# A change to a kernel

A Trainium2 kernel in raw Bass. Each change is traced through the code before it is run; then its result is given, and at the end why.

## The inputs

From the reference program:

~~~python
kernel_name = 'mk_gnn_preln_d4_gnn_r64_570b59'
~~~

The reference program's inputs, by name, type and shape:

~~~text
x: float32 [100000, 64]
src: int32 [25000]
dst: int32 [25000]
edge_attr_32: float32 [25000, 32]
L0_gnn_W_msg_w: float32 [64, 160]
L0_gnn_W_msg_b: float32 [64]
L0_gnn_W_w: float32 [128, 160]
L0_gnn_W_b: float32 [128]
L0_gnn_a: float32 [128, 1]
L1_gnn_fc_w: float32 [64, 64]
L1_gnn_fc_b: float32 [64]
L2_gnn_W1: float32 [64, 64]
L2_gnn_b1: float32 [64]
L2_gnn_W2: float32 [64, 64]
L2_gnn_b2: float32 [64]
L3_gnn_W1: float32 [64, 64]
L3_gnn_b1: float32 [64]
L3_gnn_W2: float32 [64, 64]
L3_gnn_b2: float32 [64]
~~~

## The kernel

This version passes the check below. Parts that the changes do not touch are left out, as marked.

~~~python
from contextlib import ExitStack
from functools import partial
import concourse.bass as bass
from concourse import mybir
from concourse.alu_op_type import AluOpType as ALU
F32 = mybir.dt.float32
F16 = mybir.dt.float16
I32 = mybir.dt.int32
U8 = mybir.dt.uint8
ACT = mybir.ActivationFunctionType
AX = mybir.AxisListType
P = 128
# ... lines 13 to 23 left out
GP = 4
GROUPS = -(-HQ // GP)
W = GP * P
# ... lines 27 to 77 left out
def pairs_of(g):
    return min(GP, HQ - g * GP)
# ... lines 80 to 138 left out
        D.update(rows=[a[0:P, :] for a in D["slots"]], local=[a[P:2 * P, :] for a in D["slots"]])
        K = dict(nc=nc, A=A, out=out, bank=bank, C=C, D=D, sb=sb)
        with ExitStack() as early:
            C.update(
                wm_s=sb("wm_s", [P, P], F32, early), wm_d=sb("wm_d", [P, P], F32, early),
                wm_e=sb("wm_e", [F, P], F32, early), v_s=sb("v_s", [P, 2], F32, early),
                v_d=sb("v_d", [P, 2], F32, early), v_e=sb("v_e", [F, 2], F32, early), c0=sb("c0", [P, 1], F32, early),
                bmsg=sb("bmsg", [P, 1], F32, early), dst=sb("dst_i", [P, TILES], I32, early),
                k_last=sb("k_last", [P, 256], F32, early), k_nl=sb("k_nl", [P, 256], F32, early),
                k_nprod=sb("k_nprod", [P, 256], F32, early), k_logit=sb("k_logit", [P, 256], F32, early))
            with ExitStack() as ctx:
                hist = index_phase(K, ctx)
                front_phase(K, hist)
            softmax_phase(K)
        main_phase(K)
def blocks(tile_, rows_):
    return [tile_[h * rows_:h * rows_ + rows_, h * F:h * F + F] for h in range(2)]
def by_tile(a, h):
    return a.rearrange("p (c j h) -> p j h c", j=2, h=2)[:, :, h, :]
def index_phase(K, outer):
    nc, A, C, D, bank = K["nc"], K["A"], K["C"], K["D"], K["bank"]
    H = dict(
        io=K["sb"]("iota_f16", [P, LO], F16, outer),
        shi=K["sb"]("shi", [P, TILES], F32, outer), slo=K["sb"]("slo", [P, TILES], F32, outer),
        dhi=K["sb"]("dhi", [P, TILES], F32, outer), dlo=K["sb"]("dlo", [P, TILES], F32, outer),
        w1=K["sb"]("w1", [P, TILES], F32, outer), w2=K["sb"]("w2", [P, TILES], F32, outer),
        xin=K["sb"]("xin", [P, XRING, 2 * W], F32, outer))
    held = Phase(nc)
    H["landed"] = sems(nc, held, "fr", f"xs_in:{XRING} xd_in:{XRING}")
    H["held"] = held.phase_sems
    with Phase(nc) as ctx:
        def sb(name, shape, dt=F32):
            return ctx.enter_context(nc.sbuf_tensor(name, shape, dt))
        ed = sb("ed_i", [P, 4, 256], I32)
        ef0, ef = sb("ed_f0", [P, 4, 256]), sb("ed_f", [P, 4, 256])
        turn_rows = sb("turn_rows", [P, P])
        scat_k, cnt, inv2 = sb("scat_k", [P, 256]), sb("cnt_k", [P, 256]), sb("inv2_k", [P, 256])
        same8 = sb("same8", [P, 256], U8)
        io = sb("io_i", [P, LO], I32)
        tn = sb("tn_i", [P, TILES], I32)
        pn = sb("pn_i", [P, 1], I32)
        own_i = sb("own_row_i", [P, TILES], I32)
        tnf = sb("tn_f", [P, TILES])
        pnf = sb("pn_f", [P, 1])
        first_i = sb("first_i", [P, 2, FIRST], I32)
        mid_i, mid = sb("mid_i", [P, 2], I32), sb("mid_f", [P, 2])
        crossp = sb("cross_p", [P, 1])
        hl = sb("hl_i", [P, 2, TILES], I32)
        tf = sb("tf", [P, 5, TILES])
        root = sb("root", [P, 2, TILES])
        ones = sb("ones", [P, 256])
        carry = sb("carry", [1, P])
        carry_col = sb("carry_col", [P, 1])
        wm, ww = sb("wm2", [F, 2, P]), sb("ww2", [P, 2, P])
        wm_e, ww_e = sb("wm_e2", [F, F]), sb("ww_e2", [P, F])
        wb = sb("wb", [P, 1])
        a_col = sb("a_col", [P, 1])
        a_rep = sb("a_rep", [P, P])
        fcw = sb("fcw2", [F, 2, F])
# ... lines 198 to 204 stand in the diff
            def _(v):
                n = [0]
                def link(ins):
                    n[0] += 1
                    ins.then_inc(s["v"], 1)
                    v.wait_ge(s["v"], n[0])
                v.memset(ed[:, 0:2, :], N)
                v.memset(ed[:, 2:4, :], -1).then_inc(s["cleared"], 1)
                v.memset(C["wconv"][:, :, :], 0.0)
                v.memset(C["brow"][:, :], 0.0).then_inc(s["cleared"], 1)
                link(v.memset(C["eps"][:, :], EPS))
                link(v.memset(ones[:, :], 1.0))
                link(v.memset(C["k_logit"][:, :], 0.0))
                link(v.memset(half[:, :], 0.0))
                link(v.memset(C["center"][:, :], 0.0))
                link(v.memset(C["mean"][:, :], 0.0))
                for a in (C["fc"], C["wm_s"], C["wm_d"], C["wm_e"], C["v_s"], C["v_d"], C["v_e"]):
                    link(v.memset(a[:, :], 0.0))
                for i in range(2):
                    link(v.memset(C["center"][i * F:i * F + F, i * F:i * F + F], -1.0 / F))
                    link(v.memset(C["mean"][i * F:i * F + F, i * F:i * F + F], 1.0 / F))
                    link(v.memset(half[i * F:i * F + F, i:i + 1], 1.0))
                v.wait_ge(s["pool"], 8)
                link(v.tensor_copy(turn_rows[0:64, :], C["ident"][0:64, :]))
                link(v.tensor_tensor(C["center"][:, :], C["center"][:, :], C["ident"][:, :], ALU.add))
                link(v.tensor_copy(H["io"][:, :], io[:, :]))
                link(v.tensor_copy(tnf[:, :], tn[:, :]))
                link(v.tensor_copy(pnf[:, :], pn[:, :]))
                link(v.tensor_copy(C["own"][:, :], own_i[:, :]))
                v.wait_ge(s["named"], 6 * 16)
                link(v.tensor_copy(ef0[0:64, 0:2, :], ed[0:64, 0:2, :]))
                link(v.tensor_copy(ef0[64:P, 0:2, :], ed[64:P, 0:2, ::-1]))
                mark["cast ends"] = n[0]
                v.wait_ge(s["pe"], 1)
                link(v.tensor_copy(ef[:, 0:2, :].rearrange("p a c -> p (a c)"), bank[0][:, :]))
                mark["ends"] = n[0]
                v.wait_ge(s["loaded"], NE * 16)
                link(v.tensor_copy(ef0[0:64, 2:4, :], ed[0:64, 2:4, :]))
                link(v.tensor_copy(ef0[64:P, 2:4, :], ed[64:P, 2:4, ::-1]))
                mark["cast"] = n[0]
                def columns(i):
                    got = bank[2 + i][:, 0:256].rearrange("p (j h c) -> p j h c", j=2, h=2)
                    link(v.tensor_copy(by_tile(tf[:, i, :], 0), got[:, :, 0, 0:ROWS]))
                    link(v.tensor_copy(by_tile(tf[:, i, :], 1), got[:, :, 1, 0:ROWS]))
                v.wait_ge(s["pe"], 2)
                for i, clipped in enumerate((C["src"], C["dst"])):
                    columns(i)
                    link(v.tensor_scalar(clipped[:, :], tf[:, i, :], float(N - 1), None, ALU.min))
                mark["columns"] = n[0]
                v.wait_ge(s["pe"], 3)
                link(v.tensor_copy(ef[:, 2:4, :].rearrange("p a c -> p (a c)"), bank[1][:, :]))
                same, last, nl = C["k_same"], C["k_last"], C["k_nl"]
                link(v.tensor_tensor(same[:, :], ef[:, 1, :], ef[:, 2, :], ALU.is_equal))
                link(v.tensor_copy(same8[:, :], same[:, :]))
                mark["same"] = n[0]
                link(v.tensor_tensor(last[:, :], ef[:, 1, :], ef[:, 3, :], ALU.not_equal))
                link(v.tensor_scalar(nl[:, :], last[:, :], -1.0, 1.0, ALU.mult, ALU.add))
                link(v.tensor_scalar(scat_k[:, :], last[:, :], -2.0 * N, 2.0 * N, ALU.mult, ALU.add))
                link(v.tensor_tensor(scat_k[:, :], scat_k[:, :], ef[:, 1, :], ALU.add))
# ... lines 264 to 295 left out
                for i, (hi, lo) in enumerate(((H["shi"], H["slo"]), (H["dhi"], H["dlo"]))):
# ... lines 297 to 301 left out
                link(v.scalar_tensor_tensor(C["look"][:, :], H["shi"][:, :], float(LO), H["slo"][:, :], ALU.mult, ALU.add))
                link(v.tensor_copy(C["scat"][:, :], tf[:, 2, :]))
                link(v.tensor_tensor(H["w1"][:, :], tf[:, 3, :], tnf[:, :], ALU.mult))
                link(v.tensor_scalar(H["w2"][:, :], tf[:, 3, :], pnf[:, 0:1], None, ALU.mult))
                link(v.tensor_scalar(H["dhi"][:, :], H["dhi"][:, :], -1.0, None, ALU.mult))
# ... lines 307 to 322 left out
            @block.gpsimd
            def _(g):
# ... lines 325 to 337 left out
                for target in range(2):
                    for q in range(FIRST):
                        fetch_node_rows(g, A, C, H, 2 * GP * target + 2 * q, first_i[:, target, q:q + 1])
                g.wait_ge(s["v"], mark["columns"])
                for i in range(EARLY):
                    if i >= 4 * GP or i % 2 == 1:
                        fetch_node_rows(g, A, C, H, i)
            @block.sync
            def _(sp):
                def load(dst_ap, src_ap, sem=s["weights"]):
                    sp.dma_start(dst_ap, src_ap).then_inc(sem, 16)
                def rows_of(a, lo, hi):
                    return a[lo:hi].rearrange("(p c) -> p c", c=256)
                def row_of(a, lo, hi):
                    return a[lo:hi].rearrange("(p c) -> p c", p=1)
                for i, name in enumerate(("src", "dst")):
                    sp.dma_start(first_i[:, i, :], A[name][0:FIRST * P].rearrange("(q p) -> p q", p=P),
                                 allow_slow_non_contiguous=True).then_inc(s["first"], 16)
                sp.wait_ge(s["cleared"], 1)
                full = HE + (ROWS - 1) * 256
                rest = E - full
                dst = A["dst"]
                for i, name in enumerate(("src", "dst")):
                    a = A[name]
                    load(ed[0:ROWS, i, :], rows_of(a, 0, HE), s["named"])
                    load(ed[64:KP - 1, i, :], rows_of(a, HE, full), s["named"])
                    load(ed[KP - 1:KP, i, 0:rest], row_of(a, full, E), s["named"])
                load(ed[0:1, 2, 1:256], row_of(dst, 0, 255), s["loaded"])
                load(ed[1:ROWS, 2, :], rows_of(dst, 255, HE - 1), s["loaded"])
                load(ed[64:KP - 1, 2, :], rows_of(dst, HE + 1, full + 1), s["loaded"])
                load(ed[KP - 1:KP, 2, 0:rest - 1], row_of(dst, full + 1, E), s["loaded"])
                load(ed[0:ROWS - 1, 3, :], rows_of(dst, 1, HE - 255), s["loaded"])
                load(ed[ROWS - 1:ROWS, 3, 0:255], row_of(dst, HE - 255, HE), s["loaded"])
                load(ed[64:KP - 1, 3, :], rows_of(dst, HE - 1, full - 1), s["loaded"])
                load(ed[KP - 1:KP, 3, 0:rest], row_of(dst, full - 1, E - 1), s["loaded"])
                load(mid_i[:, :], row_of(dst, HE - 1, HE + 1).broadcast_to([P, 2]), s["loaded"])
                sp.wait_ge(s["cleared"], 2)
                wc = ("L2_gnn_W1", "L2_gnn_W2", "L3_gnn_W1", "L3_gnn_W2")
                for i, name in enumerate(wc):
                    for part in blocks(C["wconv"][:, i, :], F):
                        load(part, A[name])
                bc = ("L2_gnn_b1", "L2_gnn_b2", "L3_gnn_b1", "L3_gnn_b2", "L1_gnn_fc_b")
                for i, name in enumerate(bc):
                    for h in range(2):
                        if i < 4:
                            load(C["bias"][h * F:h * F + F, i:i + 1], A[name].rearrange("(f o) -> f o", o=1))
                        else:
                            load(C["brow"][h:h + 1, h * F:h * F + F], A[name].rearrange("(o f) -> o f", o=1))
                for h in range(2):
                    load(C["bmsg"][h * F:h * F + F, :], A["L0_gnn_W_msg_b"].rearrange("(f o) -> f o", o=1))
                for tile_, tile_e, name in ((wm, wm_e, "L0_gnn_W_msg_w"), (ww, ww_e, "L0_gnn_W_w")):
                    for h in range(2):
                        load(tile_[:, 0, h * F:h * F + F], A[name][:, 0:F])
                        load(tile_[:, 1, h * F:h * F + F], A[name][:, F:2 * F])
                        load(tile_e[:, h * EF:h * EF + EF], A[name][:, 2 * F:160])
                for h in range(2):
                    load(fcw[:, h, :], A["L1_gnn_fc_w"])
                load(wb[:, :], A["L0_gnn_W_b"].rearrange("(f o) -> f o", o=1))
                load(a_col[:, :], A["L0_gnn_a"])
                sp.wait_ge(s["v"], mark["same"])
                for h in range(2):
                    load(D["same"][h:h + 1, :].rearrange("o (c k) -> (o c) k", k=256),
                         same8[64 * h:64 * h + ROWS, :], s["stored"])
                sp.wait_ge(s["v"], mark["factor"])
                for h in range(2):
                    load(D["f2"][h:h + 1, :].rearrange("o (c k) -> (o c) k", k=256),
                         inv2[64 * h:64 * h + ROWS, :], s["stored"])
                sp.wait_ge(s["stored"], 4 * 16)
                load(D["f2"][0:1, HE - 1:HE], C["f2"][P - 1:P, TILES - 2:TILES - 1], s["spread"])
                sp.wait_ge(s["spread"], 16)
            @block.tensor
            def _(pe):
                unit = C["ident"][0:KP, 0:KP]
                def columns(i, a):
                    for j in range(2):
                        last = pe.transpose(bank[2 + i][:, 128 * j:128 * j + KP], a[0:KP, 128 * j:128 * j + P], unit)
                    return last
                pe.wait_ge(s["v"], mark["cast ends"])
                pe.matmul(bank[0][:, :], turn_rows[:, :], ef0[:, 0:2, :].rearrange("p a c -> p (a c)"),
                          start=True, stop=True).then_inc(s["pe"], 1)
                pe.wait_ge(s["v"], mark["ends"])
                columns(0, ef[:, 0, :])
                columns(1, ef[:, 1, :]).then_inc(s["pe"], 1)
                pe.wait_ge(s["v"], mark["cast"])
                pe.matmul(bank[1][:, :], turn_rows[:, :], ef0[:, 2:4, :].rearrange("p a c -> p (a c)"),
                          start=True, stop=True).then_inc(s["pe"], 1)
                pe.wait_ge(s["v"], mark["scan"])
                pe.matmul(bank[0][0:1, 0:KP], C["k_prod"][0:KP, 255:256], unit, start=True, stop=True)
                pe.matmul(bank[0][0:1, 128:128 + KP], cnt[0:KP, 255:256], unit, start=True, stop=True)
                pe.matmul(bank[0][0:1, 256:256 + KP], C["k_nprod"][0:KP, 0:1], unit, start=True, stop=True) \
                    .then_inc(s["pe"], 1)
                pe.wait_ge(s["v"], mark["carry"])
                pe.matmul(bank[1][0:KP, 0:1], carry[0:1, 0:KP], ones[0:1, 0:1],
                          start=True, stop=True).then_inc(s["pe"], 1)
                pe.wait_ge(s["v"], mark["count"])
                columns(2, scat_k)
                columns(3, C["k_last"])
                columns(4, cnt).then_inc(s["pe"], 1)
                pe.wait_ge(s["v"], mark["a"])
                pe.wait_ge(s["weights"], NW * 16)
                small = C["ident"][0:F, 0:F]
                pe.transpose(bank[7][:, 0:F], wm[:, 0, 0:P], small)
                pe.transpose(bank[7][:, 64:128], wm[:, 1, 0:P], small)
                pe.transpose(bank[7][:, 128:192], fcw[:, :, :].rearrange("p a f -> p (a f)"), small)
                pe.transpose(bank[7][0:F, 192:256], wm_e[:, :], small)
                pe.matmul(bank[7][:, 256:257], ww[:, 0, 0:P], a_col[:, :], start=True, stop=True)
                pe.matmul(bank[7][:, 257:258], ww[:, 1, 0:P], a_col[:, :], start=True, stop=True)
                pe.matmul(bank[7][0:F, 258:259], ww_e[:, :], a_col[:, :], start=True, stop=True)
                pe.matmul(bank[7][:, 259:260], a_rep[:, :], wb[:, :], start=True, stop=True)
                pe.matmul(bank[7][0:2, 260:260 + P], half[:, :], C["mean"][:, :], start=True, stop=True) \
                    .then_inc(s["pe"], 1)
            @block.scalar
            def _(act):
                act.wait_ge(s["v"], mark["count"])
                act.activation(inv2[0:KP, :], inv2[0:KP, :], ACT.Sqrt).then_inc(s["act"], 1)
                act.wait_ge(s["v"], mark["degree"])
                act.activation(root[:, :, :], root[:, :, :], ACT.Sqrt).then_inc(s["act"], 1)
    return H
def limit(eng, name, rows_):
    reg = eng.alloc_register(name)
    eng.reg_mov(reg, rows_ - 1)
    return reg
def gather_tile(eng, dest, table, index):
    return eng.indirect_dma_start(out=dest, out_offset=None, in_=table,
                                  in_offset=bass.IndirectOffsetOnAxis(ap=index, axis=0))
def fetch_node_rows(eng, A, C, H, i, at=None):
    g = i // (4 * GP)
    k, w, m = g % XRING, pairs_of(g) * P, 2 * pairs_of(g)
    target, j = divmod(i - 4 * GP * g, m)
    t = 2 * GP * g + j
    index, sem = (C["dst"], H["landed"]["xd_in"][k]) if target else (C["src"], H["landed"]["xs_in"][k])
    gather_tile(eng, H["xin"][:, k, target * w + j * F:target * w + j * F + F], A["x"],
                index[:, t:t + 1] if at is None else at) \
        .then_inc(sem, 16)
def front_phase(K, H):
    nc, A, C, D, bank = K["nc"], K["A"], K["C"], K["D"], K["bank"]
    n, un = GROUPS, len(AHEAD) // 2
    R, RH, XR = 4, 16, XRING
    with Phase(nc) as ctx:
        ctx.phase_sems.extend(H["held"])
        def sb(name, shape, dt=F32):
            return ctx.enter_context(nc.sbuf_tensor(f"fr_{name}", shape, dt))
        s_hi, s_lo = sb("s_hi", [P, R, HI], F16), sb("s_lo", [P, R, LO], F16)
        d_h1, d_h2 = sb("d_h1", [P, RH, HI], F16), sb("d_h2", [P, RH, HI], F16)
        d_far = sb("d_far", [P, 2, HI], F16)
        d_lo = sb("d_lo", [P, R, LO], F16)
        tab, deg = sb("tab", [HI, 2, HALF, 2]), sb("deg", [HI, 2, HALF])
        xin = H["xin"]
        cent, square, hh = sb("cent", [P, 2 * W]), sb("square", [P, 2 * W]), sb("hh", [P, 2, 2 * W])
        var, lnv, rstd = (sb(a, [P, 16]) for a in ("var", "lnv", "rstd"))
        h1T, hdT, eT = sb("h1T", [P, W]), sb("hdT", [P, W]), sb("eT", [F, W])
        x2 = sb("x2", [P, 2, W])
        xu, ucent, usq = sb("xu", [P, 3, 2 * W]), sb("ucent", [P, 2 * W]), sb("usq", [P, 2 * W])
        uvar, ulnv, urstd = (sb(a, [P, 16]) for a in ("uvar", "ulnv", "urstd"))
        mean, factor, umean, ufactor = (bank[5][:, 16 * i:16 * i + 16] for i in range(4))
        edge, logit = sb("edge", [P, 2, W // 2]), sb("logit", [2, 2, W])
        s = sems(nc, ctx, "fr", "zeroed hot far hot_d counted tabled logged rooted stored looked kx2:2 kxd:4 kh:2 x2 edges:2 "
                 "mean cent squared var lnv rstd factor hh h1_t hd_t e_t h1T hdT e0T e1T msg logits msg_out logit_out klog:2 "
                 "u_in:3 u_kept:3 umean ucent usq uvar ulnv urstd ufactor uh u_x2 reach")
        s.update(H["landed"])
        def w_of(g):
            return pairs_of(g) * P
        def tiles(g):
            return 2 * pairs_of(g)
        def rows3(a, g):
            return a[:, 0:2 * w_of(g)].rearrange("p (t f) -> p t f", f=F)
        def of_group(a, g):
            return a[:, g * W:g * W + w_of(g)]
        def wide(col, g):
            t = 2 * tiles(g)
            return col[:, 0:t].rearrange("p (t o) -> p t o", o=1).broadcast_to([P, t, F])
        def landed(g):
            return 16 * sum(tiles(j) for j in range(g + 1) if j % XR == g % XR)
        def unit_rows(a):
            return a.rearrange("p (t f) -> p t f", f=F)
        def unit_wide(col):
            return col[:, :].rearrange("p (t o) -> p t o", o=1).broadcast_to([P, 16, F])
        def counts(g):
# ... lines 516 to 522 stand in the diff
                    k = g % 2
                    if g >= 2:
                        sp.wait_ge(s["e_t"], g - 1)
                    e = edge[:, k, :].rearrange("p (q h f) -> p q h f", h=2, f=EF)
                    m = pairs_of(g)
                    at = EPAD - g * W - m * P
                    sp.dma_start(e[:, 0:m, 0, :], A["edge_attr_32"][g * W:g * W + m * P, :]
                                 .rearrange("(q p) f -> p q f", p=P)).then_inc(s["edges"][k], 16)
                    if g > 0:
                        sp.dma_start(e[:, 0:m, 1, :], A["edge_attr_32"][at:at + m * P, :]
                                     .rearrange("(q p) f -> p q f", p=P)).then_inc(s["edges"][k], 16)
                    else:
                        whole = (E - at) // P
                        sp.dma_start(e[:, 0:whole, 1, :], A["edge_attr_32"][at:at + whole * P, :]
                                     .rearrange("(q p) f -> p q f", p=P)).then_inc(s["edges"][k], 16)
                        sp.dma_start(e[0:E - at - whole * P, whole, 1, :], A["edge_attr_32"][at + whole * P:E, :]) \
                            .then_inc(s["edges"][k], 16)
                def load_units(g):
                    if g >= 3:
                        sp.wait_ge(s["u_kept"][g % 3], g // 3 * 16)
                    for j in range(2):
                        first = node_first(AHEAD[2 * g + j])
                        sp.dma_start(unit_rows(xu[:, g % 3, j * W:j * W + W]),
                                     A["x"][first:first + UR, :].rearrange("(p r) f -> p r f", r=UR // P)) \
                            .then_inc(s["u_in"][g % 3], 16)
                def keep_units(g):
                    sp.wait_ge(s["u_x2"], g + 1)
                    sp.dma_start(D["nx"][:, 2 * g * W:2 * g * W + 2 * W], xu[:, g % 3, :]).then_inc(s["u_kept"][g % 3], 16)
                def keep_rows(g):
                    k, w = g % XR, w_of(g)
                    sp.wait_ge(s["xd_in"][k], landed(g))
                    sp.dma_start(of_group(D["res"][0], g), xin[:, k, w:2 * w]).then_inc(s["kxd"][k], 16)
                def keep_h(g):
                    sp.wait_ge(s["hh"], g + 1)
                    sp.dma_start(of_group(D["local"][0], g), hh[:, g % 2, 0:w_of(g)]).then_inc(s["kh"][g % 2], 16)
                    sp.wait_ge(s["x2"], g + 1)
                    sp.dma_start(of_group(D["lx"], g), x2[:, g % 2, 0:w_of(g)]).then_inc(s["kx2"][g % 2], 16)
                def keep_logits(g):
                    sp.wait_ge(s["logit_out"], g + 1)
                    m = w_of(g) // 256
                    for h in range(2):
                        sp.dma_start(C["k_logit"][64 * h + 2 * g:64 * h + 2 * g + m, :],
                                     logit[h:h + 1, g % 2, 0:w_of(g)].rearrange("o (c k) -> o c k", k=256)) \
                            .then_inc(s["klog"][g % 2], 16)
                sp.dma_start(C["reach"][:, :], C["dst"][P - 1:P, :]).then_inc(s["reach"], 16)
                sp.wait_ge(s["zeroed"], 1)
                load_edges(0)
                load_units(0)
                load_units(1)
                for t in range(n + 2):
                    if t + 1 < n:
                        load_edges(t + 1)
                    if t < n:
                        keep_rows(t)
                    if 0 <= t - 1 < n:
                        keep_h(t - 1)
                    if 0 <= t - 1 < un:
                        keep_units(t - 1)
                    if t + 2 < un:
                        load_units(t + 2)
# ... lines 583 to 600 left out
            @block.gpsimd
            def _(gp):
                for i in range(EARLY, 2 * TILES):
                    g = i // (4 * GP)
                    if i % (4 * GP) == 0 and g >= XR:
                        gp.wait_ge(s["x2"], g - XR + 1)
                        gp.wait_ge(s["kxd"][g % XR], g // XR * 16)
                    fetch_node_rows(gp, A, C, H, i)
# ... lines 609 to 612 left out
            @block.tensor
# ... lines 614 to 679 left out
            @block.scalar
            def _(act):
                act.preload_act_table_set("natural_log_exp_and_others")
                def hot_d(t):
# ... lines 684 to 686 left out
                    act.activation(d_far[:, t % 2, :], H["io"][:, 0:HI], ACT.Square, bias=H["dhi"][:, c]) \
# ... lines 688 to 691 left out
                    for a, weight in ((d_h1, H["w1"]), (d_h2, H["w2"])):
# ... lines 693 to 754 left out
            @block.vector
            def _(v):
                def hot(t):
# ... lines 758 to 761 left out
                    v.tensor_scalar(s_hi[:, k, :], H["io"][:, 0:HI], H["shi"][:, c], None, ALU.is_equal)
                    v.tensor_scalar(s_lo[:, k, :], H["io"][:, :], H["slo"][:, c], None, ALU.is_equal)
                    v.tensor_scalar(d_lo[:, k, :], H["io"][:, :], H["dlo"][:, c], None, ALU.is_equal) \
                        .then_inc(s["hot"], 1)
                def center(g):
                    x = xin[:, g % XR, :]
                    v.wait_ge(s["xs_in"][g % XR], landed(g))
                    v.wait_ge(s["xd_in"][g % XR], landed(g))
# ... lines 770 to 797 left out
                        .then_inc(s["x2"], 1)
                def unit_center(g):
                    x = unit_rows(xu[:, g % 3, :])
                    v.wait_ge(s["u_in"][g % 3], 32 * (g // 3 + 1))
                    v.tensor_reduce(umean[:, :], x, AX.X, ALU.add).then_inc(s["umean"], 1)
                    v.wait_ge(s["umean"], g + 1)
                    v.scalar_tensor_tensor(unit_rows(ucent[:, :]), unit_wide(umean), -1.0 / F, x, ALU.mult, ALU.add) \
                        .then_inc(s["ucent"], 1)
                def unit_variance(g):
                    v.wait_ge(s["usq"], g + 1)
                    v.tensor_reduce(uvar[:, :], unit_rows(usq[:, :]), AX.X, ALU.add).then_inc(s["uvar"], 1)
                def unit_normalise(g):
                    v.wait_ge(s["urstd"], g + 1)
                    c = unit_rows(ucent[:, :])
                    v.tensor_copy(ufactor[:, :], urstd[:, :]).then_inc(s["ufactor"], 1)
                    v.wait_ge(s["ufactor"], g + 1)
                    v.scalar_tensor_tensor(c, c, 0.0, unit_wide(ufactor), ALU.max, ALU.mult).then_inc(s["uh"], 1)
                    v.wait_ge(s["uh"], g + 1)
                    v.tensor_tensor(xu[:, g % 3, :], xu[:, g % 3, :], ucent[:, :], ALU.add).then_inc(s["u_x2"], 1)
                v.memset(edge[:, :, :], 0.0).then_inc(s["zeroed"], 1)
                for t in range(LEAD):
                    hot(t)
                for t in range(n + 1):
                    for c in counts(t)[0]:
                        hot(c)
                    if t < n:
                        center(t)
                    if t > 0:
                        edge_half(t - 1)
                    if 0 < t <= un:
                        unit_normalise(t - 1)
                    if t < un:
                        unit_center(t)
                    if t < n:
                        variance(t)
                    for c in counts(t)[1]:
                        hot(c)
                    if t < n:
                        normalise(t)
                    if t < un:
                        unit_variance(t)
                    if t == last_count:
                        v.wait_ge(s["counted"], TILES)
                        for m in range(2):
                            v.tensor_scalar(deg[:, m, :], bank[m][:, 0:HALF], 1.0, None, ALU.max).then_inc(s["tabled"], 1)
                        for m in range(2):
                            v.tensor_copy(tab[:, m, :, 0], bank[2 + m][:, 0:HALF]).then_inc(s["tabled"], 1)
def softmax_phase(K):
    nc, C, D, bank = K["nc"], K["C"], K["D"], K["bank"]
    with Phase(nc) as ctx:
        def sb(name, shape, dt=F32):
            return ctx.enter_context(nc.sbuf_tensor(f"sm_{name}", shape, dt))
        logit = sb("logit", [P, 256])
        seam, gap, peak, ends, top = (sb(a, [P, 256]) for a in ("seam", "gap", "peak", "ends", "top"))
        weight, total, share = sb("weight", [P, 256]), sb("total", [P, 256]), sb("share", [P, 256])
        r_gap, r_cross, unit = sb("r_gap", [1, KP]), sb("r_cross", [1, 1]), sb("unit", [1, 1])
        carry, final, back = sb("carry", [1, P]), sb("final", [1, P]), sb("back", [1, P])
        col = sb("col", [P, 2])
        s = sems(nc, ctx, "sm", "v pe act stored looked")
# ... lines 857 to 863 stand in the diff
                    n[0] += 1
                    ins.then_inc(s["v"], 1)
                    v.wait_ge(s["v"], n[0])
                def answered():
                    ask[0] += 1
                    v.wait_ge(s["pe"], ask[0])
                link(v.scalar_tensor_tensor(logit[0:KP, :], C["k_logit"][0:KP, :], 0.01, C["k_logit"][0:KP, :],
                                            ALU.mult, ALU.max))
                link(v.memset(unit[:, :], 1.0))
                link(v.memset(back[:, :], 0.0))
                link(v.memset(final[:, :], 0.0))
                link(v.memset(carry[:, :], 0.0))
                link(v.tensor_scalar(seam[0:KP, :], C["k_same"][0:KP, :], FAR, -FAR, ALU.mult, ALU.add))
                link(v.tensor_scalar(gap[0:KP, :], C["k_prod"][0:KP, :], FAR, -FAR, ALU.mult, ALU.add))
                link(v.tensor_scalar(r_gap[:, :], C["r_open"][:, :], FAR, -FAR, ALU.mult, ALU.add))
                link(v.tensor_scalar(r_cross[:, :], C["crossf"][0:1, :], FAR, -FAR, ALU.mult, ALU.add))
                def forward(name, out, gate, data, row_gate, gap_, op):
                    low = -FAR if op[1] == ALU.max else 0.0
                    link(v.tensor_tensor_scan(out[0:KP, :], gate[0:KP, :], data[0:KP, :], low, op[0], op[1]))
                    mark[name] = n[0]
                    answered()
                    link(v.tensor_tensor_scan(carry[0:1, 1:KP + 1], row_gate[:, :], bank[0][0:1, 0:KP], low,
                                              op[0], op[1]))
                    mark[name + " carry"] = n[0]
                    link(v.tensor_copy(final[:, 0:KP], carry[:, 1:KP + 1]))
                    cross = r_cross if op[0] == ALU.add else C["crossf"]
                    link(v.scalar_tensor_tensor(final[:, ROWS - 1:ROWS], carry[:, KP:KP + 1], cross[0:1, 0:1],
                                                carry[:, ROWS:ROWS + 1], op[0], op[1]))
                    link(v.scalar_tensor_tensor(back[:, KP:KP + 1], carry[:, ROWS:ROWS + 1], cross[0:1, 0:1],
                                                carry[:, KP:KP + 1], op[0], op[1]))
                    mark[name + " final"] = n[0]
                    answered()
                    link(v.tensor_copy(col[0:KP, 0:1], bank[1][0:KP, 0:1]))
                    link(v.scalar_tensor_tensor(out[0:KP, :], gap_[0:KP, :], col[0:KP, 0:1], out[0:KP, :], op[0], op[1]))
                    answered()
                    link(v.tensor_copy(out[0:KP, 255:256], bank[3][0:KP, 0:1]))
                def backward(name, out, data):
                    link(v.tensor_tensor(ends[0:KP, :], data[0:KP, :], C["k_last"][0:KP, :], ALU.mult))
                    link(v.tensor_tensor_scan(out[0:KP, ::-1], C["k_nl"][0:KP, ::-1], ends[0:KP, ::-1], 0.0,
                                              ALU.mult, ALU.add))
                    mark[name] = n[0]
                    answered()
                    link(v.tensor_tensor_scan(back[0:1, 0:KP][:, ::-1], C["r_nopen"][:, ::-1],
                                              bank[0][0:1, 0:KP][:, ::-1], back[0:1, KP:KP + 1], ALU.mult, ALU.add))
                    mark[name + " carry"] = n[0]
                    answered()
                    link(v.tensor_copy(col[0:KP, 1:2], bank[1][0:KP, 0:1]))
                    link(v.scalar_tensor_tensor(out[0:KP, :], C["k_nprod"][0:KP, :], col[0:KP, 1:2], out[0:KP, :],
                                                ALU.mult, ALU.add))
                forward("peak", peak, seam, logit, r_gap, gap, (ALU.add, ALU.max))
                backward("top", top, peak)
                link(v.tensor_tensor(weight[0:KP, :], logit[0:KP, :], top[0:KP, :], ALU.subtract))
                mark["shifted"] = n[0]
                v.wait_ge(s["act"], 1)
                forward("sum", total, C["k_same"], weight, C["r_open"], C["k_prod"], (ALU.mult, ALU.add))
                backward("share", share, total)
                link(v.reciprocal(share[0:KP, :], share[0:KP, :]))
                link(v.tensor_tensor(share[0:KP, :], weight[0:KP, :], share[0:KP, :], ALU.mult))
                mark["att"] = n[0]
            @block.tensor
# ... lines 924 to 938 left out
            @block.scalar
# ... lines 940 to 942 left out
            @block.gpsimd
# ... lines 944 to 947 left out
            @block.sync
# ... lines 949 to 1264 left out
def main_phase(K):
    nc, A, C, D, bank = K["nc"], K["A"], K["C"], K["D"], K["bank"]
    R = 4
    with Phase(nc) as ctx:
        def sb(name, r, shape=W):
            return ctx.enter_context(nc.sbuf_tensor(f"mn_{name}", [P, r, shape], F32))
        nd = Nodes(K, ctx)
        ring, aux, rin = sb("ring", R), sb("aux", 2), sb("rin", 3)
        scaled, fcol = sb("scaled", 1), sb("fcol", 2)
        kv = ctx.enter_context(nc.sbuf_tensor("mn_kv", [2, 2, W], F32))
        total, h = sb("total", 2), sb("h", 2)
        mixed, cent, part, square, x = sb("mixed", 1), sb("cent", 2), sb("part", 1), sb("square", 1), sb("x", 3)
        mean, var, lnv, rstd = (sb(a, r, 8) for a, r in (("mean", 1), ("var", 1), ("lnv", 1), ("rstd", 2)))
        tmp = sb("tmp", 1, 2)
        pad, scales, sums = sb("pad", 2, P), sb("scales", 1, 256), sb("sums", 1, 256)
        val, none, partn, hi = (sb(a, 1, TILES) for a in ("val", "none", "partn", "hi"))
        vi = ctx.enter_context(nc.sbuf_tensor("mn_vi", [P, TILES], I32))
        wi = ctx.enter_context(nc.sbuf_tensor("mn_wi", [P, TILES], I32))
        carry = ctx.enter_context(nc.sbuf_tensor("mn_carry", [1, P], F32))
        final = ctx.enter_context(nc.sbuf_tensor("mn_final", [1, P], F32))
        unit = ctx.enter_context(nc.sbuf_tensor("mn_unit", [1, 1], F32))
        far_i = ctx.enter_context(nc.sbuf_tensor("mn_far_i", [1, TILES], I32))
        far = ctx.enter_context(nc.sbuf_tensor("mn_far", [1, TILES], F32))
        low = ctx.enter_context(nc.sbuf_tensor("mn_low", [1, HQ], F32))
        high = ctx.enter_context(nc.sbuf_tensor("mn_high", [1, HQ], F32))
        ended = ctx.enter_context(nc.sbuf_tensor("mn_ended", [1, 4], F32))
        keep = C["keep"]
        s = sems(nc, ctx, "mn", "kv_in:2 aux_in:2 res_in:3 x_kept:3 fetched:4 gs turned total joined fcol_in:2 scaled product "
                 "mixed back part x mean cent squared var lnv rstd h row res stored h_kept:2 sent looked looked_last late late_pe so_kept open")
        def w_of(g):
            return pairs_of(g) * P
        def tiles(g):
            return 2 * pairs_of(g)
        def rows3(a, g):
            return a[:, 0:w_of(g)].rearrange("p (t f) -> p t f", f=F)
        def of_group(a, g):
            return a[:, g * W:g * W + w_of(g)]
        def group3(a, g):
            return of_group(a, g).rearrange("p (t f) -> p t f", f=F)
        def wide(col, g, at=0):
            return col[:, at:at + tiles(g)].rearrange("p (t o) -> p t o", o=1).broadcast_to([P, tiles(g), F])
        def scale(col, g):
            return wide(col, g, 2 * GP * g)
        def flat(a):
            return a.rearrange("p (t f) -> (p t) f", f=F)
        n = GROUPS
        order, ticks = ORDER, TICKS_OF
        late_looks = TILES - LOOK_FRONT - LOOK_SOFT
        mark = {}
        def at(st, g):
            return STAGES.index(st) * n + g
        def norm_at(st, g):
            return NORMS.index(st) * n + g
        def x_at(st, g):
            return "ABDF".index(st) * n + g
        def evicted(eng, st, g):
            if st in "CE":
                eng.wait_ge(s["row"], at(st, g) - n + 1)
            elif st == "B":
                eng.wait_ge(s["part"], g + 1)
            else:
                eng.wait_ge(s["x"], x_at(st, g) + 1)
        def gathers(i):
            return 16 * sum(tiles(j % n) for j in range(n, i + 1) if j % R == i % R)
        def fcol_uses(i):
# ... lines 1330 to 1336 stand in the diff
                    i = at(st, g)
                    k = i % R
                    w = w_of(g)
                    here = ring[:, k, 0:w]
                    if st == "A":
                        v.wait_ge(s["fcol_in"][i % 2], 32 * fcol_uses(i))
                        v.tensor_tensor(here, of_group(keep, g), fcol[:, i % 2, 0:w], ALU.mult).then_inc(s["gs"], 1)
                        return
                    v.wait_ge(s["fetched"][k], gathers(i))
                    if st == "B":
                        v.tensor_tensor(rows3(ring[:, k, :], g), rows3(ring[:, k, :], g), scale(C["osc"], g), ALU.mult) \
                            .then_inc(s["gs"], 1)
                    else:
                        if st in "DF":
                            v.wait_ge(s["row"], i - 2 * n + 1)
                        v.tensor_tensor(here, here, of_group(keep, g), ALU.add).then_inc(s["gs"], 1)
                def scan(st, g):
                    i = at(st, g)
                    w = w_of(g)
                    if st == "A":
                        v.wait_ge(s["gs"], i + 1)
                        source = ring[:, i % R, 0:w]
                    else:
                        v.wait_ge(s["turned"], i - n + 1)
                        source = bank[6][:, 0:w]
                    if i >= 2:
                        v.wait_ge(s["back"], i - 1)
                    if g > 0:
                        v.wait_ge(s["total"], i)
                    v.tensor_tensor_scan(total[:, i % 2, 0:w], of_group(C["same"], g), source,
                                         0.0 if g == 0 else total[:, 1 - i % 2, W - 1:W], ALU.mult, ALU.add) \
                        .then_inc(s["total"], 1)
                    if g == n - 1:
                        v.wait_ge(s["total"], i + 1)
                        end = total[:, i % 2, w - 1:w]
                        v.tensor_scalar(tmp[0:F, 0, 0:1], end[F:P, :], C["crossf"][F:P, 0:1], None, ALU.mult) \
                            .then_inc(s["joined"], 1)
                        v.wait_ge(s["joined"], 2 * STAGES.index(st) + 1)
                        v.tensor_tensor(end[0:F, :], end[0:F, :], tmp[0:F, 0, 0:1], ALU.add).then_inc(s["joined"], 1)
                    if st in "CDEF":
                        v.wait_ge(s["total"], i + 1)
                        if g == n - 1:
                            v.wait_ge(s["joined"], 2 * STAGES.index(st) + 2)
                        v.wait_ge(s["fcol_in"][i % 2], 32 * fcol_uses(i))
                        v.wait_ge(s["product"], i - n)
                        v.tensor_tensor(scaled[:, 0, 0:w], total[:, i % 2, 0:w], fcol[:, i % 2, 0:w], ALU.mult) \
                            .then_inc(s["scaled"], 1)
                def center(st, g, xin):
                    i = norm_at(st, g)
                    v.tensor_reduce(mean[:, 0, 0:tiles(g)], xin, AX.X, ALU.add).then_inc(s["mean"], 1)
                    v.wait_ge(s["mean"], i + 1)
                    v.scalar_tensor_tensor(rows3(cent[:, i % 2, :], g), wide(mean[:, 0, :], g), -1.0 / F, xin,
                                           ALU.mult, ALU.add).then_inc(s["cent"], 1)
                def finish(st, g):
                    i = at(st, g)
                    w = w_of(g)
                    out = bank[7]
                    if st in "CE":
                        return
# ... lines 1396 to 1543 left out
            @block.sync
# ... lines 1545 to 1640 left out
            @block.gpsimd
            def _(gp):
                bound_o = limit(gp, "out_limit", N)
                def fetch(st, g):
# ... lines 1645 to 1650 left out
                    elif st == "B" and 2 * GP * (g + 1) > TILES - LOOK_LAST >= 2 * GP * g:
# ... lines 1652 to 1659 left out
                    for j in range(tiles(g)):
                        t = 2 * GP * g + j
                        gather_tile(gp, ring[:, k, j * F:j * F + F], flat(D["slots"][STAGES.index(st) - 1]),
                                    C["addr"][:, t:t + 1]).then_inc(s["fetched"][k], 16)
                def send(g):
                    gp.wait_ge(s["row"], at("F", g) - n + 1)
                    for j in range(tiles(g)):
                        t = 2 * GP * g + j
# ... lines 1668 to 1681 left out
                for g in range(n):
                    if g > upto:
                        upto = next(clear)
                        q = upto * GP + pairs_of(upto) - 1
# ... lines 1686 to 1690 left out
            @block.tensor
# ... lines 1692 to 1775 left out
            @block.scalar
            def _(act):
# ... lines 1778 to 1798 left out
                def own_rows(st, g):
# ... lines 1800 to 1802 left out
                    for j in range(tiles(g)):
                        t = 2 * GP * g + j
# ... lines 1805 to 1855 left out
~~~

## The check

Each version is built for the chip and then run in the instruction-level simulator with its race detector on. The run must end, and the outputs must be finite and agree with the reference within bounds. A version can fail by a data race, a semaphore race, a deadlock, NaN or inf, wrong values, a read of memory that it has not written, or a refusal by the build. The simulator fills memory that was never written with NaN and refuses most reads of bytes that still belong to an earlier tile.

## Change 1, to the kernel above

~~~diff
--- before.py
+++ after.py
@@ -198,7 +198,7 @@
         half = sb("half", [P, 2])
         s = sems(nc, ctx, "ix", "first cleared named loaded weights pool v pe act stored spread")
         mark = {}
-        with nc.Block() as block:
+        with nc.Block(no_gpsimd_drain=True) as block:
             NE = 4 + 4 + 1
             NW = 8 + 8 + 2 + 2 + 12 + 2 + 2
             @block.vector
@@ -516,7 +516,7 @@
             first = LEAD + g * SHARED
             return range(first, min(first + SHARED // 2, TILES)), range(first + SHARED // 2, min(first + SHARED, TILES))
         last_count = -(-(TILES - LEAD) // SHARED) - 1
-        with nc.Block() as block:
+        with nc.Block(no_gpsimd_drain=True) as block:
             @block.sync
             def _(sp):
                 def load_edges(g):
@@ -857,7 +857,7 @@
         ask = [0]
         n = [0]
         mark = {}
-        with nc.Block() as block:
+        with nc.Block(no_gpsimd_drain=True) as block:
             @block.vector
             def _(v):
                 def link(ins):
@@ -1330,7 +1330,7 @@
             return sum(1 for j in range(i + 1) if j % 2 == i % 2 and order[j][0] != "B")
         def h_uses(i, k):
             return sum(1 for j in range(i) if j % 2 == k and order[j][0] in "AD")
-        with nc.Block() as block:
+        with nc.Block(no_gpsimd_drain=True) as block:
             @block.vector
             def _(v):
                 def gather_sum(st, g):
~~~

### Trace

1. Inventory, in diff order.
 - Hunk 1, `index_phase`: `nc.Block()` becomes `nc.Block(no_gpsimd_drain=True)`. It encloses the vector, gpsimd, sync, tensor and scalar bodies and the "ix" semaphores.
 - Hunk 2, `front_phase`: the same flag. It touches "fr" semaphores, the held `xs_in`/`xd_in` and buffer `xin`.
 - Hunk 3, `softmax_phase`: the same flag, "sm" semaphores, `looked` among them.
 - Hunk 4, `main_phase`: the same flag, "mn" semaphores, `fetched:4`, `ring`, `sent`, `looked`.
 No shape, index, bank or wait inside a body changes. Only the GpSimd queue's drain at each block's end goes; by its name the argument touches no other engine's drain.

2. What could the removed drain have ordered? Two kinds of GpSimd work: Pool compute instructions, and SWDGE DMAs. The Trainium skill, under PSUM, states that a drain waits for the engine to go idle, and that a sequencer increment alone is no completion signal. So check whether each Pool product is closed by a semaphore that its producer raises, or by a drain that remains.

3. Pool compute in `index_phase`. The vector body has `v.wait_ge(s["pool"], 8)` before it reads `C["ident"]`, `io`, `tn`, `pn` and `own_i`. These reads follow the wait, and the casts `H["io"]`, `tnf`, `pnf`, `C["own"]` are vector writes. The other bodies reach `C["ident"]` through `s["v"]` marks that come after it: tensor first waits `mark["cast ends"]`, and `turn_rows` is linked before that. The Pool lines themselves (325 to 337) are left out; the count of 8 is the printed closure.

4. Gathers that outlive the first block. The first two loops issue 2·FIRST gathers indexed by `first_i`, then `EARLY` ones indexed by `C["src"]`/`C["dst"]` after `g.wait_ge(s["v"], mark["columns"])`. Their destination `xin` is allocated on `outer`, so it survives the phase. Their semaphores are held: `H["held"] = held.phase_sems`, passed on by `ctx.phase_sems.extend(H["held"])`. Front's vector body reads `xin` only after `v.wait_ge(s["xs_in"][g % XR], landed(g))` and its `xd_in` twin, and `keep_rows` stores its second half after its own `sp.wait_ge(s["xd_in"][k], landed(g))`. For g = 0 with 4 pairs, `landed(0)` = 16·8 = 128 on each: all eight gathers of each side. The data needs no drain.

5. Could `first_i`, which belongs to the inner `Phase`, be overwritten by front while a gather still reads its indices? Front's first writes include `v.memset(edge...)` and `hot(t)` into `s_hi`, without a wait on `landed`. The Trainium skill says that Q7 cores compute SWDGE descriptors, so an index read belongs to the GpSimd instruction. Those gathers come early on a queue the skill calls strict FIFO per Q7 core; after them stands a wait for `mark["columns"]`, then the later gathers. FIFO issue does not by itself prove completion, so a narrow hazard is left: whether front's buffers land on `first_i`'s bytes, and whether the block's end orders descriptor generation, cannot be computed from the printed lines.

6. The front block. Gathers for i from `EARLY` to 2·TILES−1 reuse a slot after `gp.wait_ge(s["x2"], g - XR + 1)` and `kxd` ≥ 16·(g // XR). At the last group n−1, `center` waits `landed(n-1)` on both sides, and earlier slots were waited likewise. So all `xin` gathers are complete before the vector body ends, their index reads included. The `looked` gathers lie in lines left out (609 to 612), with the wait unseen.

7. Softmax: GpSimd's lines 944 to 947 are left out; a `looked` semaphore exists for them. Main: `fetch` increments `fetched[k]`, and vector waits `gathers(i)` before each use, through the last stage F group n−1. `send` is ordered after `s["row"]`; its `sent` wait is left out.

8. Could a phase's semaphore clear race a GpSimd wait? Explicit `g.wait_ge` and `gp.wait_ge` lines precede the issue they guard, so GpSimd passes them before reaching the block's end. Later DMA increments on held semaphores go to ones that are not released with the first phase.

9. Weighing. The riskiest access is the set of `first_i` reads by the first gathers against front's early writes; FIFO issue ahead of the wait for `mark["columns"]` makes it narrow, without closing it wholly. Data is closed by `landed(g)`, Pool results by `s["pool"]` ≥ 8, and ring gathers by `gathers(i)`. No certain fault shows, so a pass is expected, a data race being the main alternative.

Verdict before the run: it passes the check (chance of passing: 77 in 100).

### Result

The version failed with a data race.

~~~text
RaceCondition: Single-core race (core 0)
WRITE(fr_d_lo) without proper synchronization with prior op READ(first_i) that updates fr_xs_in0 to 16, but this WRITE only waited on fr_xs_in0 >= 0.
Prior Instruction I-289 :  PL DMACopy out=[dt.float32@xin_set:[[4096, 128], [1, 64]]] in=[dt.float32@in_x_dram_set:[[64, 100000], [1, 64]], dt.int32@first_i_set:[[8, 128], [1, 1]], R[Pool_last_index_287]] queue=qPoolDynamic mode=Copy oob_is_err=True cce_op=AluOpType.bypass single_packet=False ant_dge_precooked=False  update:S[fr_xs_in0]+=16
Current Instruction I-6020 : DVE TensorScalarPtr out=[dt.float16@fr_d_lo_set+2352:[[3136, 128], [1, 784]]] in=[dt.float16@iota_f16_set:[[784, 128], [1, 784]], dt.float32@dlo_set+3:[[196, 128], [1, 1]]] op0=AluOpType.is_equal reverse0=False op1=AluOpType.bypass reverse1=False apply_transpose=False is_tensor_scalar_addr=False is_scalar_tensor_tensor=False is_tensor_tensor_scan=False negate_second_output=False  update:S[fr_hot]++1
~~~

## Trying a fix

Step 5 found it: the WRITE of `fr_d_lo` (I-6020) hits the `first_i` bytes that gather I-289 reads, having waited only for `fr_xs_in0` >= 0. Hunk 1 removed the ordering drain. `first_i` must stay allocated through front, like `xin`; allocating it on `outer` keeps the flag.

~~~diff
--- before.py
+++ after.py
@@ -164,4 +164,5 @@
         w1=K["sb"]("w1", [P, TILES], F32, outer), w2=K["sb"]("w2", [P, TILES], F32, outer),
         xin=K["sb"]("xin", [P, XRING, 2 * W], F32, outer))
+    first_i = K["sb"]("first_i", [P, 2, FIRST], I32, outer)
     held = Phase(nc)
     H["landed"] = sems(nc, held, "fr", f"xs_in:{XRING} xd_in:{XRING}")
@@ -181,5 +182,4 @@
         tnf = sb("tn_f", [P, TILES])
         pnf = sb("pn_f", [P, 1])
-        first_i = sb("first_i", [P, 2, FIRST], I32)
         mid_i, mid = sb("mid_i", [P, 2], I32), sb("mid_f", [P, 2])
         crossp = sb("cross_p", [P, 1])
~~~

`first_i` now outlives the front block, so no front buffer can take its bytes, and `center(0)` waits for 128 on both semaphores before softmax can reuse them. The cost is 32 bytes per partition during front, a small space risk. The larger risk is a second race that this one hid: the `looked` gathers and the Pool lines of front, softmax and main are left out, and three other drains are gone. Chance of passing: 77 in 100.

The patched version passed the check.

The run confirms that the race is gone and that no later one appears; it was a simulator run, not a chip run. The patch cures the fault: it adds no wait and keeps all four flags. It gives up 32 bytes per partition through front. "must stay allocated through front" is too strong: ordering the reuse after the gathers' own semaphores would also close it. No run tested hunks 2 to 4 alone. The GpSimd lines of front, softmax and main that are left out cannot be checked by reading; for them only the passing run speaks.

## Why change 1 failed

By the message, a gather's index read stays open until its own semaphore rises. Before the change, the GpSimd drain at the end of `index_phase`'s block ordered these reads before front. After it, the first printed wait of the vector body on these semaphores is in `center`, behind the LEAD calls of `hot`. Whether a chip would suffer is not shown: by the Trainium skill the Q7 cores generate the descriptors, and they may have read the indices by then.

The trace in hindsight. Step 5 went wrong in its weighing. It named the right tile, `first_i`, and the right early writes, `hot(t)`, then discounted the pair because the gathers sit early on a "strict FIFO" queue and a wait for `mark["columns"]` follows. That wait is for vector progress and says nothing about the gathers; the step itself conceded that FIFO issue is not completion. It also took the index read to belong to the GpSimd instruction, whereas the check holds the read open until the gather's semaphore rises.

The printed code showed more: the signal of these gathers is `.then_inc(sem, 16)` on `xs_in`/`xd_in`, and no printed line makes the vector queue wait on it before the LEAD `hot` calls. Lines 758 to 761 of `hot` are left out, but the message's `fr_xs_in0 >= 0` shows that no such wait covered this write. The scopes made an overlap likely: `first_i` dies with the inner phase, and front's large buffers are allocated next. The patched version changes that scope alone.

Step 9 then ranked an open hazard below a pass. Step 4's claim that the data in `xin` needs no drain stands; the index operand was what needed ordering. Step 4 miscounts the later gathers, without effect on the verdict: the loop runs over `range(EARLY)` but skips the even values below `4 * GP`, which the first two loops issued, so it issues fewer than `EARLY`.

To carry over. When a GpSimd drain at a block's end is removed, check for every GpSimd DMA still in flight that its source and index tile, as well as its destination, are reused only by work ordered behind it, for example by a wait on that DMA's own semaphore, whichever engine does the waiting, or by another GpSimd drain that waits for that DMA.
